# Gated recurrence block, relative-position windowed attention and two feed-forward mixers

A Trainium2 kernel in raw Bass, and a series of changes to it. Each change is traced through the code, then its result is given.

The kernel runs three stages, `project`, `attend` and `finish`, that hand data on through scratch tensors in device memory. `project` and `finish` walk the batch in units of CH = 512 tokens, and `attend` walks head pairs in turns of 16 steps. In each stage the sync queue moves most of the data, gpsimd does small elementwise work (but in `attend` it only issues loads, of q, k and v among others), the scalar engine evaluates functions, the vector engine does statistics and mixing, and the tensor engine does matmuls and transposes into PSUM banks. The work of neighbouring units overlaps, and the `on` flags say which parts of a round are live. Within the rounds and turns, order between engines comes from semaphores whose awaited values are computed from the unit, batch or pair index.

## The inputs

The reference program's inputs, by name, type and shape:

~~~text
L0_attn_a_x: float32 [16, 1024, 256]
L0_attn_a_W_in: float32 [256, 256]
L0_attn_a_b_in: float32 [256]
L0_attn_a_W_gx: float32 [256, 256]
L0_attn_a_b_gx: float32 [256]
L0_attn_a_W_ga: float32 [256, 256]
L0_attn_a_b_ga: float32 [256]
L0_attn_a_a_param: float32 [256]
L0_attn_a_W_out: float32 [256, 256]
L0_attn_a_b_out: float32 [256]
L0_attn_b_Wqkv: float32 [768, 256]
L0_attn_b_bqkv: float32 [768]
L0_attn_b_Wr: float32 [257, 16]
L0_attn_b_br: float32 [257]
L0_ffn_W_r: float32 [256, 256]
L0_ffn_W_k: float32 [256, 256]
L0_ffn_W_v: float32 [256, 256]
L0_ffn_mu_r: float32 [256]
L0_ffn_mu_k: float32 [256]
~~~

## The kernel

This version passes the check below. Parts that the changes do not touch are left out, as marked.

~~~python
from contextlib import ExitStack
import numpy as np
import concourse.bass as bass
from concourse import mybir
F32 = mybir.dt.float32
F16 = mybir.dt.float16
BF16 = mybir.dt.bfloat16
ALU = mybir.AluOpType
ACT = mybir.ActivationFunctionType
AX_X = mybir.AxisListType.X
P = 128
D = 256
NF = D // P
S = 1024
CH = 512
NC = S // CH
NT = CH // P
HEADS = 16
HD = D // HEADS
WIN = 128
R = 2 * WIN + 1
EPS = 1e-5
HP = 2
NPR = HEADS // HP
VW = 32
NTI = S // P
TW = 512
WW = 3 * P
R_ONE = 4 * HD
R_FAR = R_ONE + 2
R_MAX = R_FAR + 4
K_TAB, K_MAXP, K_SC = R_FAR, R_MAX, R_MAX + 1
def dram(t, offset, ap):
    return bass.AP(tensor=t.tensor, offset=offset, ap=ap)
class Pool:
    def __init__(self, nc, ctx):
        self.nc, self.ctx = nc, ctx
    def sb(self, name, shape, dt=F32):
        return self.ctx.enter_context(self.nc.sbuf_tensor(name, shape, dt))
    def ps(self, name, shape):
        return self.ctx.enter_context(self.nc.psum_tensor(name, shape, F32))
    def sems(self, names):
        return [self.ctx.enter_context(self.nc.semaphore(n)) for n in names.split()]
class Norm:
    def __init__(self, m, tag):
        self.stats = [m.sb(f"{tag}_stats{c}", [P, NT, 6]) for c in range(2)]
        self.mv = [m.sb(f"{tag}_mv{c}", [P, NT, 2]) for c in range(2)]
        self.ve = [m.sb(f"{tag}_ve{c}", [P, NT]) for c in range(2)]
        self.rstd = [m.sb(f"{tag}_rstd{c}", [P, NT]) for c in range(2)]
        self.gap = m.sb(f"{tag}_gap", [P, 1])
        self.xn = [m.sb(f"{tag}_xn{c}", [P, NT, D]) for c in range(2)]
        (self.stats_done, self.mv_done, self.ve_done, self.rstd_done, self.norm_done,
         self.tr_ready, self.tr_copied) = m.sems(" ".join(
             f"{tag}_{n}" for n in "stats_done mv_done ve_done rstd_done norm_done tr_ready tr_copied".split()))
    def dve_stats(self, dve, u, c, src):
        for t in range(NT):
            dve.bn_stats(self.stats[c][:, t, :], src[:, t, :]).then_inc(self.stats_done, 1)
        dve.wait_ge(self.stats_done, u * NT + NT)
        dve.memset(self.gap[:], 0.0)
        for t in range(NT):
            dve.bn_aggr(self.mv[c][:, t, :], self.stats[c][:, t, :]).then_inc(self.mv_done, 1)
    def pool_rstd(self, pool, u, c, eps, minus_half):
        pool.wait_ge(self.mv_done, u * NT + NT)
        pool.tensor_tensor(self.ve[c][:], self.mv[c][:, :, 1], eps[:], ALU.add).then_inc(self.ve_done, 1)
        pool.wait_ge(self.ve_done, u + 1)
        pool.tensor_tensor(self.rstd[c][:], self.ve[c][:], minus_half[:], ALU.pow).then_inc(self.rstd_done, 1)
    def dve_apply(self, dve, u, c, src):
        dve.wait_ge(self.rstd_done, u + 1)
        for t in range(NT):
            dve.tensor_scalar(self.xn[c][:, t, :], src[:, t, :], self.mv[c][:, t, 0:1],
                              self.rstd[c][:, t:t + 1], ALU.subtract, ALU.mult).then_inc(self.norm_done, 1)
    def pe_transpose(self, pe, u, c, banks, ident, free):
        pe.wait_ge(self.norm_done, u * NT + NT)
        for f in range(NF):
# ... lines 75 to 82 left out
class Ffn:
# ... lines 84 to 101 left out
    def act_input(self, act, u, c):
        self.ln.act_copy(act, u, c, self.banks[0:2], self.xt[c][:, :, 1:])
        if c == 1:
            act.wait_ge(self.ln.tr_copied, u * NF)
            act.activation(self.xt[1][:, :, 0:1], self.xt[0][:, :, CH:CH + 1], ACT.Identity)\
               .then_inc(self.before_set, 1)
    def dve_mix(self, dve, u, b, c):
        dve.wait_ge(self.ln.tr_copied, u * NF + NF)
        if c == 1:
            dve.wait_ge(self.before_set, b + 1)
# ... lines 112 to 114 left out
        for dst, mu in ((self.xr, self.w["mu_r"]), (self.xk, self.w["mu_k"])):
            for f in range(NF):
                dve.scalar_tensor_tensor(dst[:, f, :], self.diff[:, f, :], mu[:, f:f + 1],
                                         self.xt[c][:, f, 0:CH], ALU.mult, ALU.add).then_inc(self.mixed, 1)
    def pe_rk(self, pe, u, free_r, free_k):
        pe.wait_ge(self.mixed, u * 2 * NF + NF)
# ... lines 121 to 143 left out
    def pool_square(self, pool, u):
        for o in range(NF):
            pool.wait_ge(self.k_done, u * NF + o + 1)
            pool.tensor_tensor(self.ka[:, o, :], self.kr[:, o, :], self.kr[:, o, :], ALU.mult)\
                .then_inc(self.ka_done, 1)
    def pe_v(self, pe, u, free):
        pe.wait_ge(self.ka_done, u * NF + NF)
        for h in range(2):
# ... lines 152 to 158 left out
    def dve_out(self, dve, u, x):
        for h in range(2):
            dve.wait_ge(self.v_ready, u * 2 + h + 1)
            dve.scalar_tensor_tensor(self.rv[:, 2 * h:2 * h + 2, :], self.tr[:, 2 * h:2 * h + 2, :], 1.0,
                                     self.v_banks[h][:].rearrange("p (t d) -> p t d", t=2),
                                     ALU.add, ALU.mult).then_inc(self.rv_done, 1)
        dve.wait_ge(self.rv_done, u * 2 + 2)
        dve.scalar_tensor_tensor(x[:], self.rv[:], 0.5, x[:], ALU.mult, ALU.add).then_inc(self.x_done, 1)
        dve.wait_ge(self.x_done, u + 1)
def rows(w):
    return w.rearrange("(f p) n -> p f n", p=P)
def project(nc, a, scr, nb):
    with ExitStack() as ctx:
        m = Pool(nc, ctx)
        bank = [m.ps(f"pj_bank{i}", [P, CH]) for i in range(8)]
        w_names = ["W_in", "W_gx", "W_ga", "W_out", "ffn_wr", "ffn_wk", "ffn_wv", "Wq", "Wk", "Wv"]
        w = {n: m.sb(f"pj_{n}", [P, NF, D]) for n in w_names}
        v_names = ["b_in", "b_gx", "b_ga", "a_param", "mu_r", "mu_k", "bq", "bk"]
        v = {n: m.sb(f"pj_{n}", [P, NF]) for n in v_names}
        b_out = m.sb("pj_b_out", [P, D])
        bv = m.sb("pj_bv", [P, D])
        far32 = m.sb("pj_far32", [P, NF, 32])
        far_h = m.sb("pj_far_h", [P, NF, 32], F16)
        far_l = m.sb("pj_far_l", [P, NF, 32], F16)
        bfar = m.sb("pj_bfar", [32, 1])
        ident = m.sb("pj_ident", [P, P])
        eps = m.sb("pj_eps", [P, NT])
        minus_half = m.sb("pj_minus_half", [P, NT])
        sp_a, sp_b, sp_c, decay = [m.sb(f"pj_sp{i}", [P, NF]) for i in range(4)]
        xl = [m.sb(f"pj_xl{c}", [P, NT, D]) for c in range(2)]
        xb = [m.sb(f"pj_xb{c}", [P, NT, D]) for c in range(2)]
        lnt = m.sb("pj_lnt", [P, NF, CH])
        xin = m.sb("pj_xin", [P, NF, CH])
        tgx = m.sb("pj_tgx", [P, NF, CH])
        tga = m.sb("pj_tga", [P, NF, CH])
        aa = m.sb("pj_aa", [P, NF, CH])
# ... lines 195 to 220 left out
        def rounds(eng, body):
            for u in range(4):
                body(u, u // 2, u % 2, (True, u > 0, u > 1), nu - 1 - u)
            if nb > 3:
                with eng.Fori(2, nb - 1) as b:
                    for c in range(NC):
                        body(b * NC + c, b, c, (True, True, True), 2)
            for u in range(nu - 2, nu + 2):
                body(u, u // 2, u % 2, (u < nu, u <= nu, True), nu - 1 - u)
        block = ctx.enter_context(nc.Block())
        @block.sync
        def _(sp):
            for dst, src in loads:
                sp.dma_start(dst[:], src).then_inc(w_loaded, 16)
            def load_x(b, c):
                sp.dma_start(xl[c][:], a["x"][b, c * CH:(c + 1) * CH, :].rearrange("(t p) d -> p t d", p=P))\
                  .then_inc(x_loaded[c], 16)
            load_x(0, 0)
            load_x(0, 1)
            def body(u, b, c, on, nxt):
                if on[1]:
                    c1, b1 = 1 - c, b - (1 - c)
                    sp.wait_ge(ffn.x_done, u)
                    sp.dma_start(scr["x2"][b1, c1 * CH:(c1 + 1) * CH, :].rearrange("(t p) d -> p t d", p=P), xb[c1][:])\
                      .then_inc(x2_stored[c1], 16)
                if on[2]:
                    b2, tok = b - 1, c * CH
                    for hi, lo, lo_done, name, stored in ((qh, ql, ql_done, "q", q_stored),
                                                          (kh, kl, kl_done, "k", k_stored)):
                        sp.wait_ge(lo_done, (u - 2) * NF + NF)
                        for part, src in ((1, lo), (0, hi)):
                            sp.dma_start(scr[name][part, b2, :, tok:tok + CH].rearrange("(f p) t -> p f t", p=P),
                                         src[:]).then_inc(stored, 16)
                    for part, src, done in ((0, fh, fh_done), (1, fl, fl_done)):
                        sp.wait_ge(done, u - 1)
                        for s in range(2):
                            sp.dma_start(scr["far"][part, s, b2, :, tok:tok + CH], src[s * HEADS:(s + 1) * HEADS, :])\
                              .then_inc(f_stored, 16)
                    sp.wait_ge(vv_done, (u - 2) * 2 + 2)
                    for t in range(NT):
                        sp.dma_start(scr["v"][b2, :, tok + t * P:tok + (t + 1) * P, :].rearrange("r p v -> p r v"),
                                     vp[:, t].rearrange("p (r h) v -> p r (h v)", r=NPR)).then_inc(v_stored, 16)
                if nxt >= 2:
                    sp.wait_ge(bias_added, u + 1)
                    sp.wait_ge(ln1.norm_done, u * NT + NT)
                    load_x(b + 1, c)
            rounds(sp, body)
            for sem in x2_stored:
                sp.wait_ge(sem, 16 * nb)
            for sem, n in ((q_stored, 2), (k_stored, 2), (f_stored, 4), (v_stored, NT)):
                sp.wait_ge(sem, 16 * n * nu)
        @block.gpsimd
        def _(pool):
            pool.memset(minus_half[:], -0.5).then_inc(consts_set, 1)
            pool.memset(eps[:], EPS).then_inc(consts_set, 1)
            pool.memset(vp[:], 0.0).then_inc(consts_set, 1)
            pool.wait_ge(consts_set, 3)
            pool.memset(vp[:, :, :, HD:HD + 1], 1.0).then_inc(consts_set, 1)
            pool.wait_ge(w_loaded, w_all)
            pool.tensor_scalar(w["Wk"][:], w["Wk"][:], 0.25, None, ALU.mult).then_inc(scaled, 1)
            pool.tensor_scalar(v["bk"][:], v["bk"][:], 0.25, None, ALU.mult).then_inc(scaled, 1)
            pool.tensor_scalar(v["b_gx"][:], v["b_gx"][:], 0.5, None, ALU.mult).then_inc(scaled, 1)
            pool.tensor_scalar(v["b_ga"][:], v["b_ga"][:], 0.5, None, ALU.mult).then_inc(scaled, 1)
            def body(u, b, c, on, nxt):
                if isinstance(u, int) and u == 0:
                    ln1.pool_rstd(pool, 0, 0, eps, minus_half)
                if on[0]:
                    pool.wait_ge(x_loaded[c], b * 16 + 16)
                    if on[2]:
                        pool.wait_ge(x2_stored[c], b * 16)
                        pool.wait_ge(ln3.norm_done, (u - 1) * NT)
                    pool.tensor_tensor(xb[c][:], xl[c][:], b_out[:].unsqueeze(1).to_broadcast([P, NT, D]), ALU.add)\
                        .then_inc(bias_added, 1)
                if on[1]:
                    ffn.pool_square(pool, u - 1)
                    ln3.pool_rstd(pool, u - 1, 1 - c, eps, minus_half)
                if on[0]:
                    ffn.ln.pool_rstd(pool, u, c, eps, minus_half)
                if nxt >= 1:
                    ln1.pool_rstd(pool, u + 1, 1 - c, eps, minus_half)
            rounds(pool, body)
        @block.scalar
        def _(act):
            act.wait_ge(w_loaded, w_all)
            act.wait_ge(sp_step, 1)
            act.activation(sp_b[:], sp_a[:], ACT.Exp, scale=-1.0).then_inc(sp_step, 1)
            act.wait_ge(sp_step, 2)
            act.activation(sp_c[:], sp_b[:], ACT.Ln, bias=1.0).then_inc(sp_step, 1)
            act.wait_ge(scaled, 4)
            act.wait_ge(decay_set, 1)
            def body(u, b, c, on, nxt):
                if on[0]:
                    ln1.act_copy(act, u, c, bank[0:2], lnt)
                    for o in range(NF):
                        act.wait_ge(xin_ready, u * NF + o + 1)
                        if o == 0 and on[1]:
                            act.wait_ge(xg_done, u)
                        act.activation(xin[:, o, :], bank[2 + o][:], ACT.Identity, bias=v["b_in"][:, o:o + 1])\
                           .then_inc(xin_done, 1)
                if on[1]:
                    ffn.act_input(act, u - 1, 1 - c)
                    ffn.act_rk(act, u - 1)
                if on[0]:
                    if on[1]:
                        act.wait_ge(h_done, u * NF)
                    for o in range(NF):
                        act.wait_ge(gx_ready, u * NF + o + 1)
                        act.activation(tgx[:, o, :], bank[o][:], ACT.Tanh, bias=v["b_gx"][:, o:o + 1], scale=0.5)\
                           .then_inc(gx_done, 1)
                    for o in range(NF):
                        act.wait_ge(ga_ready, u * NF + o + 1)
                        act.activation(tga[:, o, :], bank[2 + o][:], ACT.Tanh, bias=v["b_ga"][:, o:o + 1], scale=0.5)\
                           .then_inc(ga_done, 1)
                    act.wait_ge(ga_done, u * NF + NF)
                    for o in range(NF):
                        act.activation(aa[:, o, :], tga[:, o, :], ACT.Exp, bias=decay[:, o:o + 1],
                                       scale=decay[:, o:o + 1]).then_inc(a_done, 1)
                    act.wait_ge(z_done, u + 1)
                    act.activation(zz[:], zz[:], ACT.Sqrt).then_inc(sq_done, 1)
                if on[2]:
                    ln3.act_copy(act, u - 2, c, bank[4:6], lt)
                    for hi, ready, done, bb, stored, bk in ((qh, q_ready, qh_done, v["bq"], q_stored, bank[6:8]),
                                                            (kh, k_ready, kh_done, v["bk"], k_stored, bank[4:6])):
                        for o in range(NF):
                            act.wait_ge(ready, (u - 2) * NF + o + 1)
                            if o == 0:
                                wait_pos(act, stored, (u - 2) * 32)
                            act.activation(hi[:, o, :], bk[o][:], ACT.Identity, bias=bb[:, o:o + 1]).then_inc(done, 1)
                    act.wait_ge(f_ready, u - 1)
                    wait_pos(act, f_stored, (u - 2) * 64)
                    act.activation(fh[:], bank[6][0:32, :], ACT.Identity, bias=bfar[:]).then_inc(fh_done, 1)
            rounds(act, body)
        @block.vector
        def _(dve):
# ... lines 355 to 365 left out
            def ln1_of(u, b, c):
                dve.wait_ge(x_loaded[c], b * 16 + 16)
                ln1.dve_stats(dve, u, c, xl[c])
                ln1.dve_apply(dve, u, c, xl[c])
            def body(u, b, c, on, nxt):
                if on[1]:
                    ffn.dve_mix(dve, u - 1, b - (1 - c), 1 - c)
                if on[0]:
                    dve.wait_ge(gx_done, u * NF + NF)
                    dve.wait_ge(xin_done, u * NF + NF)
                    dve.scalar_tensor_tensor(tgx[:], tgx[:], 1.0, xin[:], ALU.add, ALU.mult).then_inc(xg_done, 1)
                    dve.wait_ge(a_done, u * NF + NF)
                    dve.scalar_tensor_tensor(zz[:], aa[:], -1.0, aa[:], ALU.mult, ALU.mult).then_inc(a2_done, 1)
                    dve.wait_ge(a2_done, u + 1)
                    dve.tensor_scalar(zz[:], zz[:], 1.0, 0.0, ALU.add, ALU.max).then_inc(z_done, 1)
                if on[1]:
                    ffn.dve_out(dve, u - 1, xb[1 - c])
# ... lines 383 to 396 left out
                if on[2]:
                    for hi, lo, done, lo_done, bb, stored, bk in (
                            (qh, ql, qh_done, ql_done, v["bq"], q_stored, bank[6:8]),
                            (kh, kl, kh_done, kl_done, v["bk"], k_stored, bank[4:6])):
                        for o in range(NF):
                            dve.wait_ge(done, (u - 2) * NF + o + 1)
                            if o == 0:
                                wait_pos(dve, stored, (u - 2) * 32)
                            dve.scalar_tensor_tensor(lo[:, o, :], bk[o][:], bb[:, o:o + 1], hi[:, o, :], ALU.add,
                                                     ALU.subtract).then_inc(lo_done, 1)
                    dve.wait_ge(fh_done, u - 1)
                    wait_pos(dve, f_stored, (u - 2) * 64)
# ... lines 409 to 418 left out
                if on[0]:
                    for h in range(2):
                        dve.wait_ge(y_ready, u * 2 + h + 1)
                        dve.wait_ge(bias_added, u + 1)
                        dve.tensor_tensor(xb[c][:, 2 * h:2 * h + 2, :],
                                          bank[h][:].rearrange("p (t d) -> p t d", t=2),
                                          xb[c][:, 2 * h:2 * h + 2, :], ALU.add).then_inc(x1_done, 1)
                    dve.wait_ge(x1_done, u * 2 + 2)
                    ffn.ln.dve_stats(dve, u, c, xb[c])
                if nxt >= 1:
                    ln1_of(u + 1, b + c, 1 - c)
                if on[0]:
                    ffn.ln.dve_apply(dve, u, c, xb[c])
            dve.wait_ge(consts_set, 4)
            ln1_of(0, 0, 0)
            rounds(dve, body)
        @block.tensor
        def _(pe):
            pe.wait_ge(w_loaded, w_all)
            pe.wait_ge(scaled, 4)
            pe.wait_ge(far_split, 2)
            def gate(src, wt, banks, ready, u, free):
                for o in range(NF):
                    free(o)
# ... lines 443 to 445 left out
                    mm.then_inc(ready, 1)
            def body(u, b, c, on, nxt):
                if on[0]:
                    ln1.pe_transpose(pe, u, c, bank[0:2], ident,
                                     lambda f: pe.wait_ge(x1_done, (u - 1) * 2 + f + 1) if on[1] else None)
                    pe.wait_ge(ln1.tr_copied, u * NF + NF)
                    gate(lnt, w["W_in"], bank[2:4], xin_ready, u,
                         lambda o: pe.wait_ge(ga_done, (u - 1) * NF + o + 1) if on[1] else None)
                if on[1]:
                    u1 = u - 1
                    def free_tr(f):
                        if not isinstance(u, int) or u > 2:
                            pe.wait_ge(*((vv_done, (u - 3) * 2 + 2), (kl_done, (u - 3) * NF + NF))[f])
                    ffn.ln.pe_transpose(pe, u1, 1 - c, bank[4:6], ident, free_tr)
                    def free_r(h):
                        if not isinstance(u, int) or u > 2:
                            pe.wait_ge(*((fl_done, u - 2), (vv_done, (u - 3) * 2 + 1))[h])
                        elif u == 2:
                            pe.wait_ge(ffn.rv_done, h + 1)
                    ffn.pe_rk(pe, u1, free_r, lambda o: pe.wait_ge(ffn.ln.tr_copied, u1 * NF + o + 1))
                if on[0]:
                    pe.wait_ge(xin_done, u * NF + NF)
# ... lines 468 to 471 left out
                if on[2]:
                    u2 = u - 2
                    last = on[1]
                    ln3.pe_transpose(pe, u2, c, bank[4:6], ident,
                                     lambda f: pe.wait_ge(ffn.k_done, (u - 1) * NF + f + 1) if last else
                                     pe.wait_ge(*((vv_done, u2 * 2), (kl_done, u2 * NF))[f]))
                    pe.wait_ge(ln3.tr_copied, u2 * NF + NF)
                    gate(lt, w["Wq"], bank[6:8], q_ready, u2,
                         lambda o: pe.wait_ge(ffn.rv_done, (u - 1) * 2 + o + 1) if last else
                         pe.wait_ge(*((fl_done, u2), (vv_done, u2 * 2 - 1))[o]))
                    gate(lt, w["Wk"], bank[4:6], k_ready, u2, lambda o: None)
                    pe.wait_ge(ql_done, u2 * NF + NF)
                    for f in range(NF):
                        for qq in (qh, ql):
# ... lines 486 to 510 left out
def wait_pos(eng, sem, value):
    if not isinstance(value, int) or value > 0:
        eng.wait_ge(sem, value)
BAND, LEFT, RIGHT = range(3)
# ... lines 515 to 517 left out
def attend(nc, a, scr, nb):
    npairs = nb * NPR
    LOOPS = (npairs - 2) // 3
    with ExitStack() as ctx:
# ... lines 522 to 555 left out
        N_CONST = 9
# ... lines 557 to 572 left out
        def _(sp):
            for dst, src in ((ident[:], a["ident"]), (pick[:], a["pick"]), (sel[R_ONE:R_MAX + 1, :], a["sel"]),
                             (w32[R_ONE:R_ONE + 2, :], a["br_pad"].unsqueeze(0).to_broadcast([2, TW]))):
                sp.dma_start(dst, src).then_inc(c_loaded, 16)
            for r in range(4):
                sp.dma_start(w32[r * HD:(r + 1) * HD, :], a["wr_pad"]).then_inc(c_loaded, 16)
            sp.wait_ge(wt_split, 2)
            for lo, r0, r1 in ((0, 0, 32), (1, 32, 64), (0, 64, 65), (1, 65, 66)):
                sp.dma_start(wt[r0:r1, :], (w_hi, w_lo)[lo][r0:r1, :]).then_inc(wt_loaded, 16)
            def write_tables(n, h):
                wait_pos(sp, pos_loaded[h], n * 32)
                sp.wait_ge(tab_copied, n * 16 + 8 * h + 8)
                sp.dma_start(dram(scr["tab"], h * HP * NT * P * TW, [[TW, P], [P * TW, HP * NT], [1, TW]]),
                             tab[h][:].rearrange("p h t w -> p (h t) w")).then_inc(tab_written[h], 16)
            def read_windows(n, slot, h):
                sp.wait_ge(tab_written[h], n * 16 + 16)
                for hh in range(HP):
                    sp.dma_start(pos[slot][:, hh, h * NT:(h + 1) * NT, :],
                                 dram(scr["tab"], (h * HP + hh) * NT * P * TW + P - 1,
                                      [[TW - 1, P], [P * TW, NT], [1, WW]])).then_inc(pos_loaded[h], 16)
            def load_mrow(n, slot, h):
                sp.wait_ge(mrow_copied, n * 2 + h + 1)
                for hh in range(HP):
                    sp.dma_start(qs[slot][R_MAX:R_MAX + 1, hh, h * CH:(h + 1) * CH],
                                 mrow[h][hh * NT:(hh + 1) * NT, :]).then_inc(mrow_loaded[h], 16)
            def store(n, h):
                sp.wait_ge(att_done, n * 2 + h + 1)
                sp.dma_start(dram(scr["att"], n * (S * HP * HD) + h * (CH * HP * HD),
                                  [[HP * HD, P], [P * HP * HD, NT], [1, HP * HD]]), att[h][:])\
                  .then_inc(att_stored[h], 16)
            def body(n, j, gen, on):
                if on["nxt"]:
                    write_tables(n + 1, 1)
                if on["now"]:
                    load_mrow(n, j % 3, 1)
                if on["nxt"]:
                    read_windows(n + 1, (j + 1) % 3, 1)
                if on["prev"]:
                    store(n - 1, 1)
                if on["far"]:
                    write_tables(n + 2, 0)
                if on["nxt"]:
                    load_mrow(n + 1, (j + 1) % 3, 0)
                if on["far"]:
                    read_windows(n + 2, (j + 2) % 3, 0)
                if on["now"]:
                    store(n, 0)
# ... lines 620 to 623 left out
        def _(pool):
            def load(n, slot):
                part, head = nb * D * S, HD * S
                for rep in range(2):
                    for x in range(2):
                        r0 = rep * 2 * HD + x * HD
                        pool.dma_start(qs[slot][r0:r0 + HD, :, :],
                                       dram(scr["q"], n * (HP * head) + x * part, [[S, HD], [head, HP], [1, S]]))\
                            .then_inc(q_loaded[slot], 16)
                for x in range(2):
                    pool.dma_start(qs[slot][R_FAR + 2 * x:R_FAR + 2 * x + 2, :, :],
                                   dram(scr["far"], n * (HP * S) + x * (2 * nb * HEADS * S),
                                        [[nb * HEADS * S, 2], [S, HP], [1, S]])).then_inc(q_loaded[slot], 16)
                for rep in range(2):
                    for x in range(2):
                        r0 = rep * 2 * HD + x * HD
                        for v in range(3):
                            pool.dma_start(ks[slot][r0:r0 + HD, v, :, :],
                                           dram(scr["k"], n * (HP * head) + rep * part, [[S, HD], [head, HP], [1, S]]))\
                                .then_inc(k_loaded[slot], 16)
            def load_v(n, slot):
                pool.dma_start(vs[slot][:], dram(scr["v"], n * (S * HP * VW),
                                                 [[HP * VW, P], [P * HP * VW, NTI], [1, HP * VW]]))\
                    .then_inc(v_loaded[slot], 16)
            def body(n, j, gen, on):
                if on["far"]:
                    if on["prev"]:
                        pool.wait_ge(st_ready, n * 16)
                    load(n + 2, (j + 2) % 3)
                    if on["prev"]:
                        pool.wait_ge(av_done, n * 8)
                    load_v(n + 2, (j + 2) % 3)
            turns(pool, body)
        @block.scalar
        def _(act):
            def body(n, j, gen, on):
                for k in range(16):
                    if on["now"]:
                        act.wait_ge(st_ready, n * 16 + k + 1)
                        wait_pos(act, av_done, n * 8 + k // 2 - 1)
                        act.activation(pt[k % 4][:], st_bank[k % 2][:], ACT.Exp).then_inc(exp_done, 1)
                    if on["far"]:
                        for i in [i for i in range(16) if tab_steps[i] == k]:
                            h = i // 8
                            act.wait_ge(tab_ready, (n + 2) * 16 + i + 1)
                            if i % 8 == 0:
                                wait_pos(act, tab_written[h], (n + 2) * 16)
                            act.activation(tab[h][:, (i % 8) // NT, i % NT, :], spare[:], ACT.Identity)\
                               .then_inc(tab_copied, 1)
            turns(act, body)
        @block.vector
        def _(dve):
# ... lines 676 to 688 left out
            def negate(n, h):
                dve.wait_ge(mx_done, n * 32 + 16 * h + 16)
                dve.tensor_tensor(mtop[:], mx[h][:, 0, :], mx[h][:, 1, :], ALU.max).then_inc(mtop_done, 1)
                dve.wait_ge(mtop_done, n * 2 + h + 1)
                dve.tensor_scalar(mneg[h][:], mtop[:], -1.0, None, ALU.mult).then_inc(mneg_done, 1)
            def copy_mrow(n, h):
                dve.wait_ge(mrow_ready, n * 2 + h + 1)
                wait_pos(dve, mrow_loaded[h], n * 32)
                dve.tensor_copy(mrow[h][:], spare[0:HP * NT, 0:P]).then_inc(mrow_copied, 1)
            def copy_o(n, h):
# ... lines 699 to 701 left out
            def normalise(n, h):
# ... lines 703 to 707 left out
                dve.tensor_tensor(att[h][:].rearrange("p t (h v) -> p t h v", h=HP), out[:, :, :, 0:HD],
                                  rden[:].unsqueeze(3).to_broadcast([P, NT, HP, HD]), ALU.mult).then_inc(att_done, 1)
            def body(n, j, gen, on):
                for k in range(16):
                    if k == 0 and on["now"]:
                        negate(n, 1)
                    if k == 2 and on["now"]:
                        copy_mrow(n, 1)
                    if k == 2 and on["prev"]:
                        copy_o(n - 1, 1)
                    if k == 5 and on["prev"]:
                        normalise(n - 1, 1)
                    if k == 8 and on["nxt"]:
                        negate(n + 1, 0)
                    if k == 10 and on["nxt"]:
                        copy_mrow(n + 1, 0)
                    if k == 10 and on["now"]:
                        copy_o(n, 0)
                    if k == 13 and on["now"]:
                        normalise(n, 0)
                    if on["nxt"]:
                        for kh in range(2):
                            dve.wait_ge(mx_ready, (n + 1) * 32 + 2 * k + kh + 1)
                            dve.tensor_reduce(mx[k // 8][:, kh, k % 8:k % 8 + 1], mx_bank[kh][:], AX_X, ALU.max)\
                               .then_inc(mx_done, 1)
            turns(dve, body)
        @block.tensor
        def _(pe):
            pe.wait_ge(c_loaded, 8 * 16)
            pe.wait_ge(c_set, 3 + 9 + 2)
            pe.wait_ge(wt_loaded, 4 * 16)
            def scores(n, slot, k):
                h, jp, hh = k // 8, (k % 8) // 2, k % 2
                if k % 8 == 0:
                    pe.wait_ge(mrow_loaded[h], n * 32 + 32)
                wait_pos(pe, exp_done, n * 16 + k - 1)
                for jj in range(2):
                    jt = 2 * jp + jj
                    out = st_bank[k % 2][:, jj, :]
                    tiles = range(h * NT, (h + 1) * NT)
                    runs = [(v, [i for i in tiles if test(i - jt)]) for v, test in
                            ((RIGHT, lambda x: x <= -2), (BAND, lambda x: abs(x) <= 1), (LEFT, lambda x: x >= 2))]
                    runs = [(v, r) for v, r in runs if r]
                    near = [i for v, r in runs if v == BAND for i in r]
# ... lines 752 to 762 left out
            def maxima(n, slot, k, gen):
# ... lines 764 to 768 left out
                for kh in range(2):
                    wait_pos(pe, mx_done, n * 32 + 2 * k + kh - 1)
                    out = mx_bank[kh]
                    j0 = kh * NT
# ... lines 773 to 806 left out
                mm.then_inc(av_done, 1)
            def outputs(n, h):
                pe.wait_ge(o_copied, n * 2 + h + 1)
                w = HP * (HD + 1)
                for t in range(NT):
                    mm = pe.matmul(spare[:, t * w:(t + 1) * w], os_[:, t * P:(t + 1) * P], pick[:],
                                   start=True, stop=True)
                mm.then_inc(out_ready, 1)
            def body(n, j, gen, on):
                free = (tab_copied, n * 16 + 32) if on["nxt"] else (att_done, n * 2 - 1)
                for k in range(16):
                    if on["now"]:
                        scores(n, j % 3, k)
                    if on["nxt"]:
                        maxima(n + 1, (j + 1) % 3, k, gen(1))
                    if on["far"]:
                        for i in [i for i in range(16) if tab_steps[i] == k]:
                            wait_pos(pe, *free)
                            table(n + 2, (j + 2) % 3, i, gen(2))
                            free = (tab_copied, (n + 2) * 16 + i + 1)
                    if k == 1 and on["prev"]:
                        values(n - 1, (j - 1) % 3, 7, gen(-1))
                    if k % 2 == 1 and k > 1 and on["now"]:
                        values(n, j % 3, (k - 3) // 2, gen(0))
                    if k == 1 and on["now"]:
                        wait_pos(pe, *free)
                        turn_maxima(n, 1)
                        free = (mrow_copied, n * 2 + 2)
                    if k == 4 and on["prev"]:
                        wait_pos(pe, *free)
                        outputs(n - 1, 1)
                        free = (att_done, n * 2)
                    if k == 9 and on["nxt"]:
                        wait_pos(pe, *free)
                        turn_maxima(n + 1, 0)
                        free = (mrow_copied, n * 2 + 3)
                    if k == 12 and on["now"]:
                        wait_pos(pe, *free)
                        outputs(n, 0)
                        free = (att_done, n * 2 + 1)
            turns(pe, body)
def finish(nc, a, scr, nb):
    with ExitStack() as ctx:
        m = Pool(nc, ctx)
        bank = [m.ps(f"fi_bank{i}", [P, CH]) for i in range(6)]
        w_names = ["ffn_wr", "ffn_wk", "ffn_wv"]
        w = {n: m.sb(f"fi_{n}", [P, NF, D]) for n in w_names}
        v = {n: m.sb(f"fi_{n}", [P, NF]) for n in ("mu_r", "mu_k")}
        ident = m.sb("fi_ident", [P, P])
        eps = m.sb("fi_eps", [P, NT])
        minus_half = m.sb("fi_minus_half", [P, NT])
        xl = [m.sb(f"fi_xl{c}", [P, NT, D]) for c in range(2)]
        at = [m.sb(f"fi_at{c}", [P, NT, D]) for c in range(2)]
        xb = [m.sb(f"fi_xb{c}", [P, NT, D]) for c in range(2)]
        ffn = Ffn(m, "f2", bank[0:4], bank[4:6], {"wr": w["ffn_wr"], "wk": w["ffn_wk"], "wv": w["ffn_wv"], **v})
        w_loaded, consts_set, x3_done = m.sems("f2_w_loaded f2_consts_set x3_done")
        x_loaded = m.sems("x2_loaded0 x2_loaded1")
        out_stored = m.sems("out_stored0 out_stored1")
        loads = [(w[n], rows(a[n])) for n in w_names] + [(v[n], a[n]) for n in v] + [(ident, a["ident"])]
        w_all = 16 * len(loads)
        nu = nb * NC
        def rounds(eng, body):
            for u in range(2):
                body(u, 0, u, (True, u > 0), nu - 1 - u)
            with eng.Fori(1, nb - 1) as b:
                for c in range(NC):
                    body(b * NC + c, b, c, (True, True), 2)
            for u in range(nu - 2, nu + 1):
                body(u, u // 2, u % 2, (u < nu, True), nu - 1 - u)
        block = ctx.enter_context(nc.Block())
        @block.sync
        def _(sp):
            for dst, src in loads:
                sp.dma_start(dst[:], src).then_inc(w_loaded, 16)
            def load_x(b, c):
                tok = slice(c * CH, (c + 1) * CH)
                sp.dma_start(xl[c][:], scr["x2"][b, tok, :].rearrange("(t p) d -> p t d", p=P))\
                  .then_inc(x_loaded[c], 16)
                for t in range(NT):
                    r = c * CH + t * P
                    sp.dma_start(at[c][:, t, :].rearrange("p (r v) -> p r v", r=NPR),
                                 scr["att"][b, :, r:r + P, :].rearrange("r p v -> p r v")).then_inc(x_loaded[c], 16)
            load_x(0, 0)
            load_x(0, 1)
            def body(u, b, c, on, nxt):
                if nxt >= 2:
                    sp.wait_ge(x3_done, u + 1)
                    load_x(b + 1, c)
                if on[1]:
                    c1, b1 = 1 - c, b - (1 - c)
                    sp.wait_ge(ffn.x_done, u)
                    sp.dma_start(a["out"][b1, c1 * CH:(c1 + 1) * CH, :].rearrange("(t p) d -> p t d", p=P), xb[c1][:])\
                      .then_inc(out_stored[c1], 16)
            rounds(sp, body)
            for c in range(2):
                sp.wait_ge(out_stored[c], 16 * nb)
        @block.gpsimd
        def _(pool):
            pool.memset(minus_half[:], -0.5).then_inc(consts_set, 1)
            pool.memset(eps[:], EPS).then_inc(consts_set, 1)
            pool.wait_ge(consts_set, 2)
            ffn.ln.pool_rstd(pool, 0, 0, eps, minus_half)
            def body(u, b, c, on, nxt):
                if nxt >= 1:
                    ffn.ln.pool_rstd(pool, u + 1, 1 - c, eps, minus_half)
                if on[0]:
                    ffn.pool_square(pool, u)
            rounds(pool, body)
        @block.scalar
        def _(act):
            def body(u, b, c, on, nxt):
                if on[0]:
                    ffn.act_input(act, u, c)
                    if on[1]:
                        act.wait_ge(ffn.rv_done, u * 2)
                    ffn.act_rk(act, u)
            rounds(act, body)
        @block.vector
        def _(dve):
            dve.wait_ge(w_loaded, w_all)
            ffn.dve_init(dve)
            def x3_of(u, b, c):
                dve.wait_ge(x_loaded[c], b * 80 + 80)
                wait_pos(dve, out_stored[c], b * 16)
                dve.tensor_tensor(xb[c][:], xl[c][:], at[c][:], ALU.add).then_inc(x3_done, 1)
                dve.wait_ge(x3_done, u + 1)
                ffn.ln.dve_stats(dve, u, c, xb[c])
            x3_of(0, 0, 0)
            ffn.ln.dve_apply(dve, 0, 0, xb[0])
            def body(u, b, c, on, nxt):
                if nxt >= 1 and (not on[1]):
                    x3_of(u + 1, b + c, 1 - c)
                if on[0]:
                    ffn.dve_mix(dve, u, b, c)
                if on[1]:
                    ffn.dve_out(dve, u - 1, xb[1 - c])
                    if nxt >= 1:
                        x3_of(u + 1, b + c, 1 - c)
                if nxt >= 1:
                    ffn.ln.dve_apply(dve, u + 1, 1 - c, xb[1 - c])
            rounds(dve, body)
        @block.tensor
        def _(pe):
            pe.wait_ge(w_loaded, w_all)
            def body(u, b, c, on, nxt):
                if on[0]:
                    ffn.ln.pe_transpose(pe, u, c, bank[0:2], ident,
                                        lambda f: pe.wait_ge(ffn.k_done, (u - 1) * NF + f + 1) if on[1] else None)
                if on[1]:
                    ffn.pe_v(pe, u - 1, lambda h: wait_pos(pe, ffn.rv_done, (u - 2) * 2 + h + 1))
                if on[0]:
                    ffn.pe_rk(pe, u, lambda h: pe.wait_ge(ffn.r_done, (u - 1) * 2 + h + 1) if on[1] else None,
                              lambda o: pe.wait_ge(ffn.ln.tr_copied, u * NF + o + 1))
            rounds(pe, body)
def hybrid_kernel(nc, a, out):
    nb = a["x"].shape[0]
    a = dict(a, out=out)
    def scratch(name, shape, dt=F32):
        return nc.dram_tensor(name, shape, dt).ap()
# ... lines 966 to 977 left out
def _layout(x, W_in, b_in, W_gx, b_gx, W_ga, b_ga, a_param, W_out, b_out, Wqkv, bqkv, Wr, br, W_r, W_k, W_v, mu_r, mu_k):
# ... lines 979 to 986 left out
    sel[R_MAX - R_ONE, :] = 1.0
    for x2 in (0, 2):
        sel[R_FAR - R_ONE + x2, LEFT] = 1.0
        sel[R_FAR - R_ONE + x2 + 1, RIGHT] = 1.0
    pick = np.zeros((P, HP * (HD + 1)), np.float32)
    for hh in range(HP):
        for jj in range(2):
            for r in range(HD + 1):
                pick[(2 * hh + jj) * VW + r, hh * (HD + 1) + r] = 1.0
    def cols(v):
        return v.reshape(NF, P).T
    return {
        "x": x, "W_in": W_in, "b_in": cols(b_in), "W_gx": W_gx, "b_gx": cols(b_gx), "W_ga": W_ga, "b_ga": cols(b_ga),
        "a_param": cols(a_param), "W_out": W_out, "b_out": b_out,
        "Wq": w[:, 0].reshape(D, D).T, "Wk": w[:, 1].reshape(D, D).T, "Wv": w[:, 2].reshape(D, D).T,
        "bq": cols(bb[:, 0].reshape(D)), "bk": cols(bb[:, 1].reshape(D)), "bv": bb[:, 2].reshape(D),
        "wr_pad": Wr.T[:, at], "br_pad": br[at], "far": far,
        "bfar": np.repeat(br[[0, R - 1]], HEADS).reshape(2 * HEADS, 1),
        "sel": sel, "pick": pick, "ident": np.eye(P, dtype=np.float32),
        "ffn_wr": W_r.T, "ffn_wk": W_k.T, "ffn_wv": W_v.T, "mu_r": cols(mu_r), "mu_k": cols(mu_k),
    }
_ORDER = ["L0_attn_a_x", "L0_attn_a_W_in", "L0_attn_a_b_in", "L0_attn_a_W_gx", "L0_attn_a_b_gx", "L0_attn_a_W_ga",
          "L0_attn_a_b_ga", "L0_attn_a_a_param", "L0_attn_a_W_out", "L0_attn_a_b_out", "L0_attn_b_Wqkv",
          "L0_attn_b_bqkv", "L0_attn_b_Wr", "L0_attn_b_br", "L0_ffn_W_r", "L0_ffn_W_k", "L0_ffn_W_v",
          "L0_ffn_mu_r", "L0_ffn_mu_k"]
def kernel(**inputs):
    import concourse.bacc as _bacc
    from concourse.bass_utils import run_bass_kernel_spmd as _run
    nc = _bacc.Bacc("TRN2", target_bir_lowering=False, num_devices=1)
    arrays = {f"in_{k}": np.ascontiguousarray(v)
              for k, v in _layout(*[np.asarray(inputs[n]) for n in _ORDER]).items()}
    args = {k[3:]: nc.dram_tensor(k, v.shape, mybir.dt.from_np(v.dtype), kind="ExternalInput").ap()
            for k, v in arrays.items()}
    shape = arrays["in_x"].shape
    out = nc.dram_tensor("out", shape, F32, kind="ExternalOutput").ap()
# ... lines 1022 to 1025 left out
~~~

## The check

Each version is built for the chip and then run in the instruction-level simulator with its race detector on. The run must end, and the outputs must be finite and agree with the reference within bounds. A version can fail by a data race (a PSUM bank conflict among them), a semaphore race, a deadlock, NaN or inf, wrong values, a read of memory that it has not written, or a refusal by the build. The simulator fills memory that was never written with NaN and refuses most reads of bytes that still belong to an earlier tile.

## Change 1, to the kernel above

~~~diff
--- before.py
+++ after.py
@@ -245,10 +245,10 @@
                       .then_inc(x2_stored[c1], 16)
                 if on[2]:
                     b2, tok = b - 1, c * CH
-                    for hi, lo, lo_done, name, stored in ((qh, ql, ql_done, "q", q_stored),
-                                                          (kh, kl, kl_done, "k", k_stored)):
-                        sp.wait_ge(lo_done, (u - 2) * NF + NF)
-                        for part, src in ((1, lo), (0, hi)):
+                    for (hi, lo, hd, ld, name, stored) in ((qh, ql, qh_done, ql_done, "q", q_stored),
+                                                           (kh, kl, kh_done, kl_done, "k", k_stored)):
+                        for part, src, done in ((0, hi, hd), (1, lo, ld)):
+                            sp.wait_ge(done, (u - 2) * NF + NF)
                             sp.dma_start(scr[name][part, b2, :, tok:tok + CH].rearrange("(f p) t -> p f t", p=P),
                                          src[:]).then_inc(stored, 16)
                     for part, src, done in ((0, fh, fh_done), (1, fl, fl_done)):
~~~

The change makes the sync engine store qh before ql and kh before kl, the high part after its own qh_done or kh_done wait and the low part after ql_done or kl_done. Two things are to be checked: whether qh_done and kh_done at (u - 2) * NF + NF cover every write to the buffer being stored, and whether q_stored and k_stored at (u - 2) * 32 still guard every overwrite of the four buffers.

Each round writes a buffer in NF = 2 pieces. The scalar engine's `act.activation(hi[:, o, :], ...)` adds one to `qh_done` or `kh_done` for o = 0 and 1. With i = u - 2, the awaited i * 2 + 2 is reached only when both pieces of round i are written, and that wait precedes the store of `hi`. The vector engine's `.then_inc(lo_done, 1)` counts `ql` and `kl` the same way.

A round still puts two transfers of 16 on `q_stored`, 32 in all, and likewise on `k_stored`. The scalar engine waits for i * 32 before its first write of round i. No store of round i is issued before both those writes finish, so only the 2 * i earlier transfers can meet that wait. They include the old `ql` store, issued after `ql_done`, so the vector engine's reads of the old `qh` are over too.

The vector engine's own wait for i * 32 follows `dve.wait_ge(done, (u - 2) * NF + o + 1)`, hence the scalar engine's wait. An early `qh` store only raises a count already reached.

Verdict: it passes the check.

Result: the version passed the check.

## Change 2, on top of change 1

~~~diff
--- before.py
+++ after.py
@@ -47,7 +47,6 @@
         self.mv = [m.sb(f"{tag}_mv{c}", [P, NT, 2]) for c in range(2)]
         self.ve = [m.sb(f"{tag}_ve{c}", [P, NT]) for c in range(2)]
         self.rstd = [m.sb(f"{tag}_rstd{c}", [P, NT]) for c in range(2)]
-        self.gap = m.sb(f"{tag}_gap", [P, 1])
         self.xn = [m.sb(f"{tag}_xn{c}", [P, NT, D]) for c in range(2)]
         (self.stats_done, self.mv_done, self.ve_done, self.rstd_done, self.norm_done,
          self.tr_ready, self.tr_copied) = m.sems(" ".join(
@@ -56,12 +55,11 @@
         for t in range(NT):
             dve.bn_stats(self.stats[c][:, t, :], src[:, t, :]).then_inc(self.stats_done, 1)
         dve.wait_ge(self.stats_done, u * NT + NT)
-        dve.memset(self.gap[:], 0.0)
         for t in range(NT):
             dve.bn_aggr(self.mv[c][:, t, :], self.stats[c][:, t, :]).then_inc(self.mv_done, 1)
-    def pool_rstd(self, pool, u, c, eps, minus_half):
+    def pool_rstd(self, pool, u, c, minus_half):
         pool.wait_ge(self.mv_done, u * NT + NT)
-        pool.tensor_tensor(self.ve[c][:], self.mv[c][:, :, 1], eps[:], ALU.add).then_inc(self.ve_done, 1)
+        pool.tensor_scalar(self.ve[c][:], self.mv[c][:, :, 1], EPS, None, ALU.add).then_inc(self.ve_done, 1)
         pool.wait_ge(self.ve_done, u + 1)
         pool.tensor_tensor(self.rstd[c][:], self.ve[c][:], minus_half[:], ALU.pow).then_inc(self.rstd_done, 1)
     def dve_apply(self, dve, u, c, src):
@@ -182,7 +180,6 @@
         far_l = m.sb("pj_far_l", [P, NF, 32], F16)
         bfar = m.sb("pj_bfar", [32, 1])
         ident = m.sb("pj_ident", [P, P])
-        eps = m.sb("pj_eps", [P, NT])
         minus_half = m.sb("pj_minus_half", [P, NT])
         sp_a, sp_b, sp_c, decay = [m.sb(f"pj_sp{i}", [P, NF]) for i in range(4)]
         xl = [m.sb(f"pj_xl{c}", [P, NT, D]) for c in range(2)]
@@ -272,9 +269,8 @@
         @block.gpsimd
         def _(pool):
             pool.memset(minus_half[:], -0.5).then_inc(consts_set, 1)
-            pool.memset(eps[:], EPS).then_inc(consts_set, 1)
             pool.memset(vp[:], 0.0).then_inc(consts_set, 1)
-            pool.wait_ge(consts_set, 3)
+            pool.wait_ge(consts_set, 2)
             pool.memset(vp[:, :, :, HD:HD + 1], 1.0).then_inc(consts_set, 1)
             pool.wait_ge(w_loaded, w_all)
             pool.tensor_scalar(w["Wk"][:], w["Wk"][:], 0.25, None, ALU.mult).then_inc(scaled, 1)
@@ -283,7 +279,7 @@
             pool.tensor_scalar(v["b_ga"][:], v["b_ga"][:], 0.5, None, ALU.mult).then_inc(scaled, 1)
             def body(u, b, c, on, nxt):
                 if isinstance(u, int) and u == 0:
-                    ln1.pool_rstd(pool, 0, 0, eps, minus_half)
+                    ln1.pool_rstd(pool, 0, 0, minus_half)
                 if on[0]:
                     pool.wait_ge(x_loaded[c], b * 16 + 16)
                     if on[2]:
@@ -293,11 +289,11 @@
                         .then_inc(bias_added, 1)
                 if on[1]:
                     ffn.pool_square(pool, u - 1)
-                    ln3.pool_rstd(pool, u - 1, 1 - c, eps, minus_half)
-                if on[0]:
-                    ffn.ln.pool_rstd(pool, u, c, eps, minus_half)
+                    ln3.pool_rstd(pool, u - 1, 1 - c, minus_half)
+                if on[0]:
+                    ffn.ln.pool_rstd(pool, u, c, minus_half)
                 if nxt >= 1:
-                    ln1.pool_rstd(pool, u + 1, 1 - c, eps, minus_half)
+                    ln1.pool_rstd(pool, u + 1, 1 - c, minus_half)
             rounds(pool, body)
         @block.scalar
         def _(act):
@@ -429,7 +425,7 @@
                     ln1_of(u + 1, b + c, 1 - c)
                 if on[0]:
                     ffn.ln.dve_apply(dve, u, c, xb[c])
-            dve.wait_ge(consts_set, 4)
+            dve.wait_ge(consts_set, 3)
             ln1_of(0, 0, 0)
             rounds(dve, body)
         @block.tensor
@@ -580,8 +576,8 @@
             for lo, r0, r1 in ((0, 0, 32), (1, 32, 64), (0, 64, 65), (1, 65, 66)):
                 sp.dma_start(wt[r0:r1, :], (w_hi, w_lo)[lo][r0:r1, :]).then_inc(wt_loaded, 16)
             def write_tables(n, h):
+                sp.wait_ge(tab_copied, n * 16 + 8 * h + 8)
                 wait_pos(sp, pos_loaded[h], n * 32)
-                sp.wait_ge(tab_copied, n * 16 + 8 * h + 8)
                 sp.dma_start(dram(scr["tab"], h * HP * NT * P * TW, [[TW, P], [P * TW, HP * NT], [1, TW]]),
                              tab[h][:].rearrange("p h t w -> p (h t) w")).then_inc(tab_written[h], 16)
             def read_windows(n, slot, h):
@@ -813,7 +809,7 @@
                                    start=True, stop=True)
                 mm.then_inc(out_ready, 1)
             def body(n, j, gen, on):
-                free = (tab_copied, n * 16 + 32) if on["nxt"] else (att_done, n * 2 - 1)
+                free = (tab_copied, n * 16 + 32)
                 for k in range(16):
                     if on["now"]:
                         scores(n, j % 3, k)
@@ -853,7 +849,6 @@
         w = {n: m.sb(f"fi_{n}", [P, NF, D]) for n in w_names}
         v = {n: m.sb(f"fi_{n}", [P, NF]) for n in ("mu_r", "mu_k")}
         ident = m.sb("fi_ident", [P, P])
-        eps = m.sb("fi_eps", [P, NT])
         minus_half = m.sb("fi_minus_half", [P, NT])
         xl = [m.sb(f"fi_xl{c}", [P, NT, D]) for c in range(2)]
         at = [m.sb(f"fi_at{c}", [P, NT, D]) for c in range(2)]
@@ -903,12 +898,11 @@
         @block.gpsimd
         def _(pool):
             pool.memset(minus_half[:], -0.5).then_inc(consts_set, 1)
-            pool.memset(eps[:], EPS).then_inc(consts_set, 1)
-            pool.wait_ge(consts_set, 2)
-            ffn.ln.pool_rstd(pool, 0, 0, eps, minus_half)
+            pool.wait_ge(consts_set, 1)
+            ffn.ln.pool_rstd(pool, 0, 0, minus_half)
             def body(u, b, c, on, nxt):
                 if nxt >= 1:
-                    ffn.ln.pool_rstd(pool, u + 1, 1 - c, eps, minus_half)
+                    ffn.ln.pool_rstd(pool, u + 1, 1 - c, minus_half)
                 if on[0]:
                     ffn.pool_square(pool, u)
             rounds(pool, body)
~~~

The change drops the gap memset and the eps tiles, lowers the consts_set waits, swaps two waits in write_tables, and gives the tensor engine's free one starting value on every turn. Two things are to be checked: whether bn_aggr reads finished stats with only the stats_done wait before it, and whether tab_copied reaches n * 16 + 32 on every turn that waits on that free.

The four `bn_stats` of unit u each add one to `stats_done` on completion. When the vector engine reaches `dve.wait_ge(self.stats_done, u * NT + NT)` it has issued exactly that many, so the wait needs all of them finished. `bn_aggr` reads complete stats without the memset.

`tab_copied` is raised only by the scalar engine under `on["far"]`, 16 times per pair, for pair n + 2. With `npairs = nb * NPR` it ends at npairs * 16. In the turn n = npairs - 1 no pair n + 1 or n + 2 exists, yet `free` starts at n * 16 + 32, which is npairs * 16 + 16. That is 16 above the total. No `table` step replaces `free`, and at k == 1 `wait_pos(pe, *free)` stands before `turn_maxima(n, 1)`.

The tensor engine stops there. The vector engine's `copy_mrow(n, 1)` then waits on `mrow_ready`, the sync engine's `load_mrow` on `mrow_copied`, and the scalar engine on `st_ready` for scores queued behind the stuck wait. None of them has a `tab_copied` increment left, so the kernel deadlocks.

Verdict: it deadlocks.

Result: the version deadlocked.

~~~text
DeadlockException: Deadlock detected!
simulate(): machine quiescent with 5 timeline(s) still parked — deadlock:
  The program has branches, so an instruction said to be still to come may never run.
  Core 0: PE is stuck at I-8290 (EventSemaphore, just before kernel.py:789): tab_copied (Sem180) is 2048 and must be >= 2064. Everything found on this core that adds to it has run; ACT I-4329 (Activation, kernel.py:667) is the last in program order.
  Core 0: SP is stuck at I-3278 (DMACopy, kernel.py:592): mrow_copied (Sem186) is 255 and must be >= 256. DVE I-5445 (TensorCopy, kernel.py:693) would add 1, but comes 1 instruction after I-5444, where DVE is stuck.
[cut]
~~~

## Change 3, on top of change 1

~~~diff
--- before.py
+++ after.py
@@ -47,7 +47,6 @@
         self.mv = [m.sb(f"{tag}_mv{c}", [P, NT, 2]) for c in range(2)]
         self.ve = [m.sb(f"{tag}_ve{c}", [P, NT]) for c in range(2)]
         self.rstd = [m.sb(f"{tag}_rstd{c}", [P, NT]) for c in range(2)]
-        self.gap = m.sb(f"{tag}_gap", [P, 1])
         self.xn = [m.sb(f"{tag}_xn{c}", [P, NT, D]) for c in range(2)]
         (self.stats_done, self.mv_done, self.ve_done, self.rstd_done, self.norm_done,
          self.tr_ready, self.tr_copied) = m.sems(" ".join(
@@ -56,12 +55,11 @@
         for t in range(NT):
             dve.bn_stats(self.stats[c][:, t, :], src[:, t, :]).then_inc(self.stats_done, 1)
         dve.wait_ge(self.stats_done, u * NT + NT)
-        dve.memset(self.gap[:], 0.0)
         for t in range(NT):
             dve.bn_aggr(self.mv[c][:, t, :], self.stats[c][:, t, :]).then_inc(self.mv_done, 1)
-    def pool_rstd(self, pool, u, c, eps, minus_half):
+    def pool_rstd(self, pool, u, c, minus_half):
         pool.wait_ge(self.mv_done, u * NT + NT)
-        pool.tensor_tensor(self.ve[c][:], self.mv[c][:, :, 1], eps[:], ALU.add).then_inc(self.ve_done, 1)
+        pool.tensor_scalar(self.ve[c][:], self.mv[c][:, :, 1], EPS, None, ALU.add).then_inc(self.ve_done, 1)
         pool.wait_ge(self.ve_done, u + 1)
         pool.tensor_tensor(self.rstd[c][:], self.ve[c][:], minus_half[:], ALU.pow).then_inc(self.rstd_done, 1)
     def dve_apply(self, dve, u, c, src):
@@ -182,7 +180,6 @@
         far_l = m.sb("pj_far_l", [P, NF, 32], F16)
         bfar = m.sb("pj_bfar", [32, 1])
         ident = m.sb("pj_ident", [P, P])
-        eps = m.sb("pj_eps", [P, NT])
         minus_half = m.sb("pj_minus_half", [P, NT])
         sp_a, sp_b, sp_c, decay = [m.sb(f"pj_sp{i}", [P, NF]) for i in range(4)]
         xl = [m.sb(f"pj_xl{c}", [P, NT, D]) for c in range(2)]
@@ -272,9 +269,8 @@
         @block.gpsimd
         def _(pool):
             pool.memset(minus_half[:], -0.5).then_inc(consts_set, 1)
-            pool.memset(eps[:], EPS).then_inc(consts_set, 1)
             pool.memset(vp[:], 0.0).then_inc(consts_set, 1)
-            pool.wait_ge(consts_set, 3)
+            pool.wait_ge(consts_set, 2)
             pool.memset(vp[:, :, :, HD:HD + 1], 1.0).then_inc(consts_set, 1)
             pool.wait_ge(w_loaded, w_all)
             pool.tensor_scalar(w["Wk"][:], w["Wk"][:], 0.25, None, ALU.mult).then_inc(scaled, 1)
@@ -283,7 +279,7 @@
             pool.tensor_scalar(v["b_ga"][:], v["b_ga"][:], 0.5, None, ALU.mult).then_inc(scaled, 1)
             def body(u, b, c, on, nxt):
                 if isinstance(u, int) and u == 0:
-                    ln1.pool_rstd(pool, 0, 0, eps, minus_half)
+                    ln1.pool_rstd(pool, 0, 0, minus_half)
                 if on[0]:
                     pool.wait_ge(x_loaded[c], b * 16 + 16)
                     if on[2]:
@@ -293,11 +289,11 @@
                         .then_inc(bias_added, 1)
                 if on[1]:
                     ffn.pool_square(pool, u - 1)
-                    ln3.pool_rstd(pool, u - 1, 1 - c, eps, minus_half)
-                if on[0]:
-                    ffn.ln.pool_rstd(pool, u, c, eps, minus_half)
+                    ln3.pool_rstd(pool, u - 1, 1 - c, minus_half)
+                if on[0]:
+                    ffn.ln.pool_rstd(pool, u, c, minus_half)
                 if nxt >= 1:
-                    ln1.pool_rstd(pool, u + 1, 1 - c, eps, minus_half)
+                    ln1.pool_rstd(pool, u + 1, 1 - c, minus_half)
             rounds(pool, body)
         @block.scalar
         def _(act):
@@ -429,7 +425,7 @@
                     ln1_of(u + 1, b + c, 1 - c)
                 if on[0]:
                     ffn.ln.dve_apply(dve, u, c, xb[c])
-            dve.wait_ge(consts_set, 4)
+            dve.wait_ge(consts_set, 3)
             ln1_of(0, 0, 0)
             rounds(dve, body)
         @block.tensor
@@ -580,8 +576,8 @@
             for lo, r0, r1 in ((0, 0, 32), (1, 32, 64), (0, 64, 65), (1, 65, 66)):
                 sp.dma_start(wt[r0:r1, :], (w_hi, w_lo)[lo][r0:r1, :]).then_inc(wt_loaded, 16)
             def write_tables(n, h):
+                sp.wait_ge(tab_copied, n * 16 + 8 * h + 8)
                 wait_pos(sp, pos_loaded[h], n * 32)
-                sp.wait_ge(tab_copied, n * 16 + 8 * h + 8)
                 sp.dma_start(dram(scr["tab"], h * HP * NT * P * TW, [[TW, P], [P * TW, HP * NT], [1, TW]]),
                              tab[h][:].rearrange("p h t w -> p (h t) w")).then_inc(tab_written[h], 16)
             def read_windows(n, slot, h):
@@ -853,7 +849,6 @@
         w = {n: m.sb(f"fi_{n}", [P, NF, D]) for n in w_names}
         v = {n: m.sb(f"fi_{n}", [P, NF]) for n in ("mu_r", "mu_k")}
         ident = m.sb("fi_ident", [P, P])
-        eps = m.sb("fi_eps", [P, NT])
         minus_half = m.sb("fi_minus_half", [P, NT])
         xl = [m.sb(f"fi_xl{c}", [P, NT, D]) for c in range(2)]
         at = [m.sb(f"fi_at{c}", [P, NT, D]) for c in range(2)]
@@ -903,12 +898,11 @@
         @block.gpsimd
         def _(pool):
             pool.memset(minus_half[:], -0.5).then_inc(consts_set, 1)
-            pool.memset(eps[:], EPS).then_inc(consts_set, 1)
-            pool.wait_ge(consts_set, 2)
-            ffn.ln.pool_rstd(pool, 0, 0, eps, minus_half)
+            pool.wait_ge(consts_set, 1)
+            ffn.ln.pool_rstd(pool, 0, 0, minus_half)
             def body(u, b, c, on, nxt):
                 if nxt >= 1:
-                    ffn.ln.pool_rstd(pool, u + 1, 1 - c, eps, minus_half)
+                    ffn.ln.pool_rstd(pool, u + 1, 1 - c, minus_half)
                 if on[0]:
                     ffn.pool_square(pool, u)
             rounds(pool, body)
~~~

The change drops the gap memset, replaces the eps tiles with an immediate EPS in pool_rstd, lowers the consts_set waits by one, and swaps two waits in write_tables. Two things are to be checked: whether bn_aggr reads finished stats with only the stats_done wait before it, and whether each new consts_set value still covers the writes to minus_half and vp that its waiter relies on.

Each of the NT = 4 `bn_stats` of unit u adds one to `stats_done`. On reaching the wait for u * NT + NT the vector engine has issued exactly that many for this `Norm`, so all must have completed. The Trainium skill, on the page VectorE: DVE Perf Modes, says that a semaphore removes the stale same-engine read. The memset was a second guard, and `bn_aggr` reads finished stats.

In `project` gpsimd now adds one for `minus_half` and one for the zero memset of `vp`. The column memset is issued behind `pool.wait_ge(consts_set, 2)`, so 2 means both are complete and the ones land on zeroed bytes. The column memset makes 3, and the vector engine waits for 3, so it sees all of `vp` set. `minus_half` is read by gpsimd behind its wait for 2. In `finish` one memset makes 1, awaited before the first `pool_rstd`. `EPS` is an immediate, so no eps tile is read.

In `write_tables` both waits still precede the DMA, and nothing is issued between them.

Verdict: it passes the check.

Result: the version passed the check.

## Change 4, on top of change 3

~~~diff
--- before.py
+++ after.py
@@ -425,7 +425,7 @@
                     ln1_of(u + 1, b + c, 1 - c)
                 if on[0]:
                     ffn.ln.dve_apply(dve, u, c, xb[c])
-            dve.wait_ge(consts_set, 3)
+            dve.wait_ge(consts_set, 4)
             ln1_of(0, 0, 0)
             rounds(dve, body)
         @block.tensor
~~~

The change raises the vector engine's wait on consts_set in project, before ln1_of(0, 0, 0), from 3 to 4. Two things are to be checked: whether the increments issued on consts_set in project add up to the awaited value, and whether ln1_of(0, 0, 0) can start early enough for the mv_done wait in ln1.pool_rstd to be met.

The gpsimd block of `project` adds to `consts_set` three times: the memset of `minus_half`, the zero memset of `vp`, and the memset of `vp[:, :, :, HD:HD + 1]` behind `pool.wait_ge(consts_set, 2)`. Nothing later in that block adds to it. The semaphore ends at 3, and `dve.wait_ge(consts_set, 4)` asks for one more than will ever come.

That wait stands ahead of `ln1_of(0, 0, 0)`, whose `bn_aggr` instructions are the source of the first NT = 4 counts of `mv_done`. In its first body gpsimd calls `ln1.pool_rstd(pool, 0, 0, minus_half)`, which waits for `mv_done` at 4 while it is 0.

The rest follows. gpsimd never reaches the `bias_added` increment, for which the sync engine waits before `load_x(b + 1, c)`. The vector engine never runs `dve_apply`, so the tensor engine stays at `norm_done` for 4, and the scalar engine gets no transposed input or `xin_ready`. No engine that could still move holds a `consts_set` increment: a deadlock at the very start.

Verdict: it deadlocks.

Result: the version deadlocked.

~~~text
DeadlockException: Deadlock detected!
simulate(): machine quiescent with 64 timeline(s) still parked — deadlock:
  core 0 I-1109: parked on SemWait { wait: SyncWait { sync_type: semaphore, id: 138, ant_name: Some("consts_set"), wait_mode: sem_ge_imm, wait_value: Some(4), wait_reg: None }, receive_overhead_ns: 11 }
  core 0 I-1981: parked on DeviceAcquire { device: Engine { engine: PE, component: WAIT_STAGE }, role: OTHER, parts: DeviceParts { mask: 65535, mode: 0 } }
  core 0 I-1981: parked on SemWait { wait: SyncWait { sync_type: semaphore, id: 104, ant_name: Some("ln1_norm_done"), wait_mode: sem_ge_imm, wait_value: Some(4), wait_reg: None }, receive_overhead_ns: 29 }
  core 0 I-1982: parked on DeviceAcquire { device: Engine { engine: PE, component: WAIT_STAGE }, role: OTHER, parts: DeviceParts { mask: 65535, mode: 0 } }
[cut]
~~~

## Change 5, on top of change 3

~~~diff
--- before.py
+++ after.py
@@ -242,10 +242,10 @@
                       .then_inc(x2_stored[c1], 16)
                 if on[2]:
                     b2, tok = b - 1, c * CH
-                    for (hi, lo, hd, ld, name, stored) in ((qh, ql, qh_done, ql_done, "q", q_stored),
-                                                           (kh, kl, kh_done, kl_done, "k", k_stored)):
-                        for part, src, done in ((0, hi, hd), (1, lo, ld)):
-                            sp.wait_ge(done, (u - 2) * NF + NF)
+                    for hi, lo, lo_done, name, stored in ((qh, ql, ql_done, "q", q_stored),
+                                                          (kh, kl, kl_done, "k", k_stored)):
+                        sp.wait_ge(lo_done, (u - 2) * NF + NF)
+                        for part, src in ((1, lo), (0, hi)):
                             sp.dma_start(scr[name][part, b2, :, tok:tok + CH].rearrange("(f p) t -> p f t", p=P),
                                          src[:]).then_inc(stored, 16)
                     for part, src, done in ((0, fh, fh_done), (1, fl, fl_done)):
~~~

The change makes the sync engine wait once per tensor, on ql_done or kl_done, and then store the low part before the high part. Two things are to be checked: whether ql_done and kl_done at (u - 2) * NF + NF also imply that qh and kh are fully written, and whether q_stored and k_stored still count 32 per round for the waits that guard overwriting.

The vector engine writes `lo[:, o, :]` from `hi[:, o, :]`, and before each piece it runs `dve.wait_ge(done, (u - 2) * NF + o + 1)`. With i = u - 2, `ql_done` reaches i * 2 + 2 only after the piece o = 1, which waited for `qh_done` at i * 2 + 2. By then the scalar engine has finished both pieces of `qh`. One wait on `ql_done` therefore covers the two stores behind it, low part and high part, and `kl_done` covers `kh` and `kl` alike.

The loop `for part, src in ((1, lo), (0, hi))` issues two transfers with `.then_inc(stored, 16)`, which is 32 per round; part 1 is still the low half and part 0 the high half. Before overwriting in round i, both the scalar and the vector engine wait for i * 32. The stores of round i start only after both engines have passed those waits and written, so only the 2 * i transfers of earlier rounds can supply the count. Every old buffer has been read out when it is overwritten, and the final wait of 16 * 2 * nu still matches.

Verdict: it passes the check.

Result: the version passed the check.

## Change 6, on top of change 3

~~~diff
--- before.py
+++ after.py
@@ -735,7 +735,7 @@
             def scores(n, slot, k):
                 h, jp, hh = k // 8, (k % 8) // 2, k % 2
                 if k % 8 == 0:
-                    pe.wait_ge(mrow_loaded[h], n * 32 + 32)
+                    pe.wait_ge(mrow_loaded[h], n * 16 + 16)
                 wait_pos(pe, exp_done, n * 16 + k - 1)
                 for jj in range(2):
                     jt = 2 * jp + jj
~~~

The change lowers the tensor engine's wait on mrow_loaded[h] in scores from n * 32 + 32 to n * 16 + 16. Two things are to be checked: whether the awaited value implies that both transfers of load_mrow for pair n and half h have landed, and whether some other wait orders the matmuls' reads of row R_MAX of qs[slot] after those transfers.

`load_mrow` issues HP = 2 transfers for pair n and half h, each with `.then_inc(mrow_loaded[h], 16)`, so one pair adds 32. They fill row R_MAX of `qs[slot]`, one for each head hh. At n = 0 the tensor engine now waits for 16, half of that. The Trainium skill, on the page DMA: Bandwidth & Descriptors, says that completion is not FIFO per issuing engine and that two DMAs in flight on one semaphore fill each other's count. Either transfer, or a mix, can supply the 16. At n = 1 the awaited 32 is met by pair 0 alone.

The other waits around `scores` count other things. `exp_done` counts finished exponentials. `mrow_copied`, awaited through `free`, counts copies into `mrow`, the source of the transfers, and not their arrival in `qs`. The `n * 32` wait in `copy_mrow` concerns earlier pairs.

No wait orders the matmuls of steps k = 0 and k = 8 after both transfers. The first such wait, on `mrow_loaded[0]` for pair 0, is already a semaphore race, and a chip could read a stale row there.

Verdict: it fails with a semaphore race.

Result: the version failed with a semaphore race.

~~~text
SemaphoreRace: PE (I-5649) waits for semaphore $207 mrow_loaded0 >= 16, which can be met by SP (I-3025) (incremented it to 16) and also by SP (I-3026) (incremented it to 32): on hardware the wait may pass after either.
~~~

## Change 7, on top of change 3

~~~diff
--- before.py
+++ after.py
@@ -987,17 +987,15 @@
         for jj in range(2):
             for r in range(HD + 1):
                 pick[(2 * hh + jj) * VW + r, hh * (HD + 1) + r] = 1.0
-    def cols(v):
-        return v.reshape(NF, P).T
     return {
-        "x": x, "W_in": W_in, "b_in": cols(b_in), "W_gx": W_gx, "b_gx": cols(b_gx), "W_ga": W_ga, "b_ga": cols(b_ga),
-        "a_param": cols(a_param), "W_out": W_out, "b_out": b_out,
+        "x": x, "W_in": W_in, "b_in": b_in, "W_gx": W_gx, "b_gx": b_gx, "W_ga": W_ga, "b_ga": b_ga,
+        "a_param": a_param, "W_out": W_out, "b_out": b_out,
         "Wq": w[:, 0].reshape(D, D).T, "Wk": w[:, 1].reshape(D, D).T, "Wv": w[:, 2].reshape(D, D).T,
-        "bq": cols(bb[:, 0].reshape(D)), "bk": cols(bb[:, 1].reshape(D)), "bv": bb[:, 2].reshape(D),
+        "bq": bb[:, 0].reshape(D), "bk": bb[:, 1].reshape(D), "bv": bb[:, 2].reshape(D),
         "wr_pad": Wr.T[:, at], "br_pad": br[at], "far": far,
         "bfar": np.repeat(br[[0, R - 1]], HEADS).reshape(2 * HEADS, 1),
         "sel": sel, "pick": pick, "ident": np.eye(P, dtype=np.float32),
-        "ffn_wr": W_r.T, "ffn_wk": W_k.T, "ffn_wv": W_v.T, "mu_r": cols(mu_r), "mu_k": cols(mu_k),
+        "ffn_wr": W_r.T, "ffn_wk": W_k.T, "ffn_wv": W_v.T, "mu_r": mu_r, "mu_k": mu_k,
     }
 _ORDER = ["L0_attn_a_x", "L0_attn_a_W_in", "L0_attn_a_b_in", "L0_attn_a_W_gx", "L0_attn_a_b_gx", "L0_attn_a_W_ga",
           "L0_attn_a_b_ga", "L0_attn_a_a_param", "L0_attn_a_W_out", "L0_attn_a_b_out", "L0_attn_b_Wqkv",
~~~

The change removes the cols helper from _layout, so the bias, a_param and mu vectors are passed to the kernel flat instead of as [P, NF] arrays. Two things are to be checked: whether every other line of _layout works without cols, and whether the loads in project and finish put element f * P + p of each flat vector at [p, f] of its v tile.

`cols` was defined just before the `return`, so no earlier line of `_layout` could call it, and the diff rewrites all eight calls: `b_in`, `b_gx`, `b_ga`, `a_param`, `bq`, `bk`, `mu_r` and `mu_k`. `_layout` runs and returns flat vectors of D = 256 elements.

In `finish` the load list holds `[(v[n], a[n]) for n in v]`, with `v[n]` a [P, NF] = [128, 2] tile. A transfer between unlike shapes pairs elements in order; `load_mrow` already relies on that, with 4 rows of 128 going to one row of 512. The 256 elements therefore fit, and [p, f] receives element 2 * p + f.

The kernel needs element f * 128 + p there, because `rows` splits features as `(f p)` and `dve_mix` multiplies `self.diff[:, f, :]` by `mu[:, f:f + 1]`. The two indices agree only at [0, 0] and [127, 1]; [0, 1] gets element 1 in place of 128. So 254 of 256 channels mix tokens with another channel's coefficient, and `a["out"]` gets finite but wrong values.

Verdict: it gives wrong values.

Result: the version gave wrong values.

~~~text
output 0 (16, 1024, 256): relative error 4.716e-01 (under 2e-2 is asked for); farthest at (0, 307, 251): -2.059319496154785 for 1.798158049583435
~~~
